# A change to a kernel

A Trainium2 kernel in Tile for eight cores. Each change is traced through the code before it is run; then its result is given, and at the end why.

## The inputs

From the reference program:

~~~python
kernel_name = 'mk_adaln_d1_jaxref_r4_22f9aa'
~~~

The reference program's inputs, by name, type and shape, before any split over the cores:

~~~text
L0_attn_x: bfloat16 [2, 1024, 512]
L0_attn_Wq: bfloat16 [512, 512]
L0_attn_Wk: bfloat16 [32, 512]
L0_attn_Wv: bfloat16 [32, 512]
L0_attn_Wo: bfloat16 [512, 512]
L0_attn_w_pre: bfloat16 [512]
L0_attn_w_qn: bfloat16 [32]
L0_attn_w_kn: bfloat16 [32]
L0_ffn_router_weight: bfloat16 [64, 512]
L0_ffn_e_bias: bfloat16 [64]
L0_ffn_w_gate: bfloat16 [64, 512, 176]
L0_ffn_w_up: bfloat16 [64, 512, 176]
L0_ffn_w_down: bfloat16 [64, 176, 512]
L0_ffn_sh_gate: bfloat16 [512, 176]
L0_ffn_sh_up: bfloat16 [512, 176]
L0_ffn_sh_down: bfloat16 [176, 512]
L0_c: bfloat16 [2, 512]
L0_wmod: bfloat16 [512, 3072]
~~~

## The kernel

This version passes the check below. Parts that the changes do not touch are left out, as marked.

~~~python
import numpy as np
import ml_dtypes
import concourse.bass as bass
from concourse import mybir
from concourse.libnrt import CoreAddress
from concourse.replica_groups import get_dma_mask_from_physical, logical_to_physical_core_id
BF = mybir.dt.bfloat16
F16 = mybir.dt.float16
F32 = mybir.dt.float32
I32 = mybir.dt.int32
AF = mybir.ActivationFunctionType
ALU = mybir.AluOpType
AX = mybir.AxisListType
GROUPS = [list(range(8))]
SYNC = mybir.DependencyInfo(mybir.DependencyClass.Sync, mybir.DependencyReason.DATA)
def input_shard_spec():
    return {
        "L0_attn_x": ("core_a", None, None),
        "L0_c": ("core_a", None),
        "L0_ffn_w_gate": (("core_a", "core_b", "hbm"), None, None),
        "L0_ffn_w_up": (("core_a", "core_b", "hbm"), None, None),
        "L0_ffn_w_down": (("core_a", "core_b", "hbm"), None, None),
    }
def _consts():
    p = np.arange(128)
    j, i2 = p // 16, p % 16
    eye = np.eye(128)
    blk = (p[:, None] // 32 == p[None, :] // 32) * 1.0
    l1 = (j[:, None] < j[None, :]) / 16.0
    bd = (j[:, None] == j[None, :]) / 16.0
    l2 = ((j[:, None] == j[None, :]) & (i2[:, None] < i2[None, :])) / 16.0
    ones = np.ones((128, 128))
    cb = np.concatenate([eye, blk, ones], 1).astype(ml_dtypes.bfloat16)
    cb2 = np.concatenate([l1, bd, l2, ones / 16.0, eye / 16.0, 256.0 * eye], 1).astype(ml_dtypes.bfloat16)
    sel = np.zeros((128, 8, 128))
    for bl in range(8):
        for a in range(16):
            sel[a * 8 + np.arange(8), bl, bl * 16 + a] = 1.0
    rid = np.zeros((128, 2, 4, 2))
    for r in range(4):
        for b in range(2):
            for m in range(2):
                rid[:, b, r, m] = (4 * b + r) * 256 + 2 * p + m + 1
    ridx = np.repeat(rid.reshape(128, 16, 1), 8, 2)
    dm = (p[:, None] % 8 == np.arange(8)[None, :]) * 1.0
    c16 = np.concatenate([sel.reshape(128, 1024), ridx.reshape(128, 128), dm], 1).astype(np.float16)
    c32 = eye.astype(np.float32)
    d = np.arange(32)
    inv = 1.0 / 10000.0 ** (np.arange(0, 32, 2, dtype=np.float32) / 32)
    o = np.arange(256)
    rope = np.zeros((4, 128, 2, 256), np.float32)
    mask = np.zeros((4, 4, 32, 160))
    c = np.arange(32)
    tq = np.zeros((4, 128, 2), np.float32)
    for r in range(4):
        tok = 128 * (o // 32) + 32 * r + o % 32
        ang = (tok[None, :].astype(np.float32) * inv[d % 16][:, None]).astype(np.float32)
        sgn = np.where(d < 16, -1.0, 1.0)[:, None]
        rope[r, :, 0] = np.tile(np.cos(ang), (4, 1))
        rope[r, :, 1] = np.tile(np.sin(ang) * sgn, (4, 1))
        mask[r, :, 0, :128] = p // 32 > r
        mask[r, :, 1:, 32 * r:32 * r + 32] = np.eye(32)[1:]
        mask[r, :, :, 128:] = -30000.0 * (c[:, None] > c[None, :])
        mask[r, :, 0, 128:] = -30000.0
        tq[r] = tok.reshape(2, 128).T
    key = np.ascontiguousarray(np.broadcast_to(np.arange(1024.0, dtype=np.float32), (128, 1024)))
    return cb, cb2, c16, c32, rope.reshape(4, 128, 512), mask.reshape(4, 128, 160).astype(ml_dtypes.bfloat16), tq, key
def kernel(tc, ins, outs):
    nc = tc.nc
    x_d, c_d = ins["L0_attn_x"], ins["L0_c"]
    out = outs[0]
    cb_n, cb2_n, c16_n, c32_n, rope_n, mask_n, tq_n, key_n = _consts()
    cb_d = nc.inline_tensor(cb_n, "cst_bf")
    cb2_d = nc.inline_tensor(cb2_n, "cst_bf2")
    c16_d = nc.inline_tensor(c16_n, "cst_f16")
    c32_d = nc.inline_tensor(c32_n, "cst_f32")
    rope_d = nc.inline_tensor(rope_n, "cst_rope")
    mask_d = nc.inline_tensor(mask_n, "cst_mask")
    tq_d = nc.inline_tensor(tq_n, "cst_tq")
    key_d = nc.inline_tensor(key_n, "cst_key")
    hall = nc.dram_tensor("hall", [2048, 512], BF)
    paccs = [nc.dram_tensor("pacc%d" % a, [2048, 512], BF) for a in range(1)]
    rowd = nc.dram_tensor("rowd", [12, 128], BF)
    rowg = nc.dram_tensor("rowg", [2, 4, 128], F32)
    V, S, T, G, SY = nc.vector, nc.scalar, nc.tensor, nc.gpsimd, nc.sync
    pid = nc.partition_id()
    rr = pid % 4
    bb = pid // 4
    def after(inst, dep):
        tc.add_manual_dep(inst.ins, dep.ins.name, SYNC, reason="start after")
        return inst
    S.preload_act_table_set("natural_log_exp_and_others")
    with tc.sbuf_pool(name="cst", bufs=1) as cp, tc.sbuf_pool(name="main", bufs=1) as mp:
        def ctile(shape, dt, name):
            return cp.tile(shape, dt, name=name)
        x_sb = ctile([128, 2, 512], BF, "x_sb")
        cbt = ctile([128, 3, 128], BF, "cbt")
        cbt2 = ctile([128, 6, 128], BF, "cbt2")
        rows = ctile([10, 128], BF, "rows")
        wq_sb = ctile([128, 4, 512], BF, "wq_sb")
        wkv_sb = ctile([32, 2, 512], BF, "wkv_sb")
        rope = ctile([128, 2, 256], F32, "rope")
        msk = ctile([128, 160], BF, "msk")
        ident32 = ctile([128, 128], F32, "ident32")
        c16 = ctile([128, 1160], F16, "c16")
        wo_sb = ctile([128, 4, 512], BF, "wo_sb")
        wr_sb = ctile([64, 512], BF, "wr_sb")
# ... lines 108 to 113 left out
        shd = ctile([88, 2, 512], BF, "shd")
        kb = ctile([128, 8, 4, 32], BF, "kb")
        vsb = ctile([128, 8, 32], BF, "vsb")
        qT = ctile([128, 4, 256], BF, "qT")
        oT = ctile([128, 4, 2, 128], BF, "oT")
        osq = ctile([128, 4, 2, 128], BF, "osq")
        woT = ctile([128, 4, 512], BF, "woT")
        wrP = ctile([128, 4, 2, 64], F32, "wrP")
        CL = ctile([128, 2, 64], F32, "CL")
# ... lines 123 to 134 left out
        sbb, cbb = cbsb[:, 0, :], cbsb[:, 1, :]
        ident, blk, ones = cbt[:, 0, :], cbt[:, 1, :], cbt[:, 2, :]
        selm = c16[:, 0:1024].rearrange("p (a b) -> p a b", a=8)
        ridx = c16[:, 1024:1152]
        dmask = c16[:, 1152:1160]
        ENG = {mybir.EngineType.PE, mybir.EngineType.Activation, mybir.EngineType.DVE, mybir.EngineType.Pool}
        with tc.psum_pool(name="psS", bufs=3) as sp, tc.psum_pool(name="psO", bufs=1) as op_, tc.manual_schedule(engines=ENG):
          with tc.sbuf_pool(name="w1", bufs=1) as wp, tc.sbuf_pool(name="w2", bufs=3) as wa:
            wmod = wp.tile([128, 4, 3072], BF, name="wmod")
            wmod_v = ins["L0_wmod"][:, :].rearrange("(k p) n -> p k n", p=128)
            xv = x_d[0, :, :].rearrange("(j r i m) f -> j r i (m f)", r=4, i=16, m=2)
            S.dma_start(out=rows[0:4, :], in_=c_d[0, :].rearrange("(k p) -> k p", p=128))
            SY.dma_start(out=x_sb[:].rearrange("p m f -> p (m f)"), in_=xv[:, bass.ds(rr, 1), :, :].rearrange("j a i f -> j (a i) f"))
            S.dma_start(out=cbt[:].rearrange("p a b -> p (a b)"), in_=cb_d[:, :])
            G.dma_start(out=rows[8:9, :].rearrange("o (a d) -> o a d", a=4), in_=ins["L0_attn_w_qn"][:].unsqueeze(0).unsqueeze(0).broadcast_to([1, 4, 32]))
# ... lines 150 to 155 left out
            S.dma_start(out=wq_sb[:], in_=ins["L0_attn_Wq"][:, :].rearrange("(o p) n -> p o n", p=128))
            SY.dma_start(out=rope[:].rearrange("p a b -> p (a b)"), in_=rope_d[bass.ds(rr, 1), :, :].rearrange("a p f -> (a p) f"))
            SY.dma_start(out=msk[:], in_=mask_d[bass.ds(rr, 1), :, :].rearrange("a p f -> (a p) f"))
            SY.dma_start(out=wmod[:, :, 1024:3072], in_=wmod_v[:, :, 1024:3072])
            def S_():
                return sp.tile([128, 2, 512], F32, name="S")
            def Sb_():
                return sp.tile([128, 2, 1024], BF, name="S")
            def O_(shape, dt=F32):
                return op_.tile(shape, dt, name="O")
            def M_(shape, dt=F32):
                return op_.tile(shape, dt, name="M")
            wz = wp.tile([128, 512], BF, name="wz")
            V.memset(wz[:].bitcast(I32), 0)
            warm_ps = [O_([128, 512])]
            def warm(n, cols=512):
                for _ in range(n):
                    T.matmul(warm_ps[0][:, 0:cols], wz[:, 0:128], wz[:, 0:cols], start=True, stop=True)
            eps_ln = ctile([128, 1], F32, "eps_ln")
            eps_rms = ctile([128, 1], F32, "eps_rms")
            ones32 = wp.tile([128, 128], F32, name="ones32")
            zt = wp.tile([128, 2048], BF, name="zt")
# ... lines 178 to 181 left out
            rT_ps = M_([128, 4], BF)
            T.transpose(rT_ps[:], rows[0:4, :], ident[0:4, 0:4])
            kps = Sb_()
            kpv = kps[:, 0, 0:256].rearrange("p (a k d) -> p a k d", a=2, k=4)
            for k in range(4):
                for a in range(2):
                    T.transpose(kpv[:, a, k, :], wkv_sb[:, a, 128 * k:128 * k + 128], ident[0:32, 0:32])
            warm(5)
            rT = wp.tile([128, 10], F32, name="rT")
            sil = wp.tile([128, 4], F32, name="sil")
            sc = wp.tile([128, 4, 2], BF, name="sc")
            wkv = wp.tile([128, 2, 4, 32], BF, name="wkv")
            V.tensor_copy(rT[:, 0:4], rT_ps[:])
            S.activation(sil[:], rT[:, 0:4], AF.Exp, scale=-1.0)
            V.tensor_scalar(sil[:], sil[:], 1.0, None, ALU.add)
            V.reciprocal(sil[:], sil[:])
            V.tensor_tensor(sil[:], sil[:], rT[:, 0:4], ALU.mult)
            V.tensor_copy(sc[:, :, 0], sil[:])
# ... lines 200 to 202 left out
            wkT = wp.tile([128, 4, 2, 128], BF, name="wkT")
# ... lines 204 to 209 left out
            st = wp.tile([128, 2, 6], F32, name="st")
            mv = wp.tile([128, 2, 2], F32, name="mv")
            rs = wp.tile([128, 2], F32, name="rs")
            xn = wp.tile([128, 2, 512], BF, name="xn")
            for m in range(2):
                V.bn_stats(st[:, m, :], x_sb[:, m, :])
            for m in range(2):
                V.bn_aggr(mv[:, m, :], st[:, m, :])
            S.activation(rs[:], mv[:, :, 1], AF.Ln, bias=eps_ln[:])
            S.activation(rs[:], rs[:], AF.Exp, scale=-0.5)
            for m in range(2):
                V.tensor_scalar(xn[:, m, :], x_sb[:, m, :], mv[:, m, 0:1], rs[:, m:m + 1], ALU.subtract, ALU.mult)
            def modT_mm(ps, cols, ks=range(4)):
                n = len(cols)
                for k in ks:
                    for c_ in range(n):
                        T.matmul(ps[:, c_, :], wmod[:, k, cols[c_]:cols[c_] + 128], sc[:, k, :], start=(k == 0 and c_ == 0), stop=(k == 3 and c_ == n - 1))
# ... lines 227 to 229 left out
            wqT = wp.tile([128, 4, 512], BF, name="wqT")
            wqR = wp.tile([128, 4, 512], BF, name="wqR")
            wqp = Sb_()
            def wq_tr(kh):
                for kk in range(2):
                    for oc in range(4):
                        T.transpose(wqp[:, kh, 512 * kk + 128 * oc:512 * kk + 128 * oc + 128], wq_sb[:, oc, 128 * (2 * kh + kk):128 * (2 * kh + kk) + 128], ident)
            def wq_ev(kh):
                S.copy(wqT[:, 2 * kh:2 * kh + 2, :].rearrange("p a b -> p (a b)"), wqp[:, kh, :])
            def wq_rot(kh):
                s4 = wqT[:, 2 * kh:2 * kh + 2, :].rearrange("p k (a h d) -> p (k a) h d", a=16, h=2)
                r4 = wqR[:, 2 * kh:2 * kh + 2, :].rearrange("p k (a h d) -> p (k a) h d", a=16, h=2)
                V.tensor_copy(r4[:, :, 0, :], s4[:, :, 1, :])
                V.tensor_copy(r4[:, :, 1, :], s4[:, :, 0, :])
            wq_tr(0)
            wq_ev(0)
            hps = Sb_()
            hv = hps[:].rearrange("p b (k m t) -> p (b k) m t", k=4, m=2)
            hvk = lambda k: hps[:, k // 2, 512 * (k % 2):512 * (k % 2) + 256].rearrange("p (m t) -> p m t", m=2)
            for k in range(4):
                for m in range(2):
                    T.transpose(hvk(k)[:, m, :], xn[:, m, 128 * k:128 * k + 128], ident)
            modT_mm(mA, colsA, (2, 3))
            V.tensor_reduce(modc[:, 0:8], mA[:], AX.X, ALU.add)
            V.tensor_scalar(modc[:, 4:8], modc[:, 4:8], 1.0, None, ALU.add)
            wq_tr(1)
            h1T = wp.tile([128, 4, 128, 2], BF, name="h1T")
# ... lines 257 to 271 left out
            sqk = wp.tile([128, 256], BF, name="sqk")
# ... lines 273 to 275 left out
            rstk = wp.tile([128, 256], F32, name="rstk")
            S.activation(rstk[:], ssk[:], AF.Ln, scale=1.0 / 32, bias=eps_rms[:])
            S.activation(rstk[:], rstk[:], AF.Exp, scale=-0.5)
            t1k = wp.tile([128, 256], F32, name="t1k")
            t2k = wp.tile([128, 256], F32, name="t2k")
# ... lines 281 to 285 left out
            wkq = wp.tile([128, 1], F32, name="wkq")
# ... lines 287 to 289 left out
            kT = wp.tile([128, 256], BF, name="kT")
            vT = wp.tile([32, 256], BF, name="vT")
# ... lines 292 to 296 left out
            kall = wp.tile([128, 8, 256], BF, name="kall")
            vall = wp.tile([32, 8, 256], BF, name="vall")
            qst = {}
            def q_mm(pr):
                qp = S_()
                for rot in range(2):
                    for gi in range(2):
                        for k in range(4):
                            T.matmul(qp[:, rot, 256 * gi:256 * gi + 256], (wqR if rot else wqT)[:, k, 128 * (2 * pr + gi):128 * (2 * pr + gi) + 128], h1[:, k, :], start=(k == 0), stop=(k == 3))
                qst[pr] = qp
            def q_act(pr):
                qp = qst[pr]
                sq = wp.tile([128, 512], BF, name="sqq")
# ... lines 310 to 312 left out
                rst = wp.tile([128, 512], F32, name="rstq")
                S.activation(rst[:], ss[:], AF.Ln, scale=1.0 / 32, bias=eps_rms[:])
                S.activation(rst[:], rst[:], AF.Exp, scale=-0.5)
                t1 = wp.tile([128, 2, 256], F32, name="t1q")
                t2 = wp.tile([128, 2, 256], F32, name="t2q")
# ... lines 318 to 320 left out
            def q_fin(pr, t1, t2, rst, E):
                E.tensor_tensor(t1[:], t1[:], t2[:], ALU.add)
                E.tensor_tensor(qT[:, 2 * pr:2 * pr + 2, :], t1[:], rst[:].rearrange("p (g o) -> p g o", g=2), ALU.mult)
# ... lines 324 to 331 left out
            vb = wp.tile([32, 8, 4, 32], BF, name="vb")
# ... lines 333 to 346 left out
            PIECES = (((0, 0), (1, 256), (7, 480)), ((2, 0), (3, 192), (4, 352)), ((5, 0), (6, 96)))
            WID = (512, 480, 160)
            steps = [(g, u, hp) for g in range(4) for u in range(3) for hp in range(2)]
            S_t, P_t, O_t = {}, {}, {}
            def emit_S(i):
                g, u, hp = steps[i]
                st_ = S_t[i] = S_()
                last = len(PIECES[u]) - 1
                for q, (jx, off) in enumerate(PIECES[u]):
                    n = 256 - 32 * jx
                    for hh in range(2):
                        hs = slice(64 * hp + 32 * hh, 64 * hp + 32 * hh + 32)
                        T.matmul(st_[:, hh, off:off + n], kb[hs, jx].rearrange("p r i -> p (r i)"), qT[hs, g, 32 * jx:256], start=(q == 0), stop=False)
                    for hh in range(2):
                        hs = slice(64 * hp + 32 * hh, 64 * hp + 32 * hh + 32)
                        T.matmul(st_[:, hh, off:off + 32], msk[hs, 0:128], msk[hs, 128:160], start=False, stop=(q == last))
            def emit_exp(i):
                g, u, hp = steps[i]
                pt = P_t[i] = wa.tile([128, 2, 512], BF, name="P", bufs=4)
                S.activation(pt[:, :, 0:WID[u]], S_t[i][:, :, 0:WID[u]], AF.Exp)
            def emit_PV(s_):
                g, u, _ = steps[2 * s_]
                if u == 0:
                    O_t[g] = O_([128, 2, 256])
                O = O_t[g]
                for w_i in range(2):
                    for (jx, off) in PIECES[u]:
                        n = 256 - 32 * jx
                        for h in range(4):
                            lt = vsb[:, jx, :] if w_i == 0 else ones[:, 0:32]
                            T.matmul(O[32 * h:32 * h + 32, w_i, 32 * jx:256], lt, P_t[2 * s_ + h // 2][:, h % 2, off:off + n], start=(jx == 0 and w_i == 0), stop=(jx == 6 and w_i == 1))
            oc_t = {}
            def norm_copy(g):
                oc_t[g] = wa.tile([128, 2, 256], F32, name="ocp")
                V.tensor_copy(oc_t[g][:], O_t[g][:])
            def norm_rec(g, q0, q1):
                V.reciprocal(oc_t[g][:, 1, 64 * q0:64 * q1], oc_t[g][:, 1, 64 * q0:64 * q1])
            def norm_fin(g):
                V.tensor_tensor(oT[:, g].rearrange("p m t -> p t m"), oc_t[g][:, 0, :].rearrange("p (t m) -> p t m", m=2), oc_t[g][:, 1, :].rearrange("p (t m) -> p t m", m=2), ALU.mult)
                G.tensor_tensor(osq[:, g], oT[:, g], oT[:, g], ALU.mult)
            colsB = [1536 + 128 * i for i in range(8)]
            colsG = [1024 + 128 * i for i in range(4)] + [2560 + 128 * i for i in range(4)]
            sg = wp.tile([128, 8], F32, name="sg")
            rsb_ = wp.tile([8, 128], BF, name="rsb_")
            rsg_ = wp.tile([8, 128], F32, name="rsg_")
            rsi_ = wp.tile([8, 128], F32, name="rsi_")
            wqk = wp.tile([128, 2], F32, name="wqk")
            wabb = wp.tile([128, 1], BF, name="wabb")
            fl = wp.tile([1, 2], F32, name="fl")
            fi = wp.tile([1, 1], I32, name="fi")
            hold = {}
            def f_modb():
                hold["b"] = M_([128, 8, 2])
                modT_mm(hold["b"], colsB)
            def g_modb():
                V.tensor_reduce(modc[:, 8:16], hold["b"][:], AX.X, ALU.add)
                V.tensor_scalar(modc[:, 12:16], modc[:, 12:16], 1.0, None, ALU.add)
            def f_modg():
                hold["g"] = M_([128, 8, 2])
                modT_mm(hold["g"], colsG)
            def g_modg():
                V.tensor_reduce(modg[:], hold["g"][:], AX.X, ALU.add)
                V.tensor_scalar(sg[:], modg[:], 0.0, 2.0, ALU.is_ge, ALU.mult)
                V.scalar_tensor_tensor(modg[:], modg[:], -1.0, modg[:], ALU.mult, ALU.max)
                V.tensor_scalar(modg[:], modg[:], 0.25, None, ALU.max)
                V.scalar_tensor_tensor(modg[:], sg[:], -1.0, modg[:], ALU.add, ALU.mult)
                for oc in range(4):
                    G.tensor_scalar(wo_sb[:, oc, :], wo_sb[:, oc, :], modg[:, oc:oc + 1], None, ALU.mult)
            def f_rows():
                hold["r"] = M_([8, 2, 128])
                T.transpose(hold["r"][0:8, 0, :], modc[:, 8:16], ident32[:])
                T.transpose(hold["r"][0:8, 1, :], modg[:], ident32[:])
            def g_rows():
                V.tensor_copy(rsb_[:], hold["r"][0:8, 0, :])
                V.tensor_copy(rsg_[:], hold["r"][0:8, 1, :])
                SY.dma_start(out=rowd[0:8, :], in_=rsb_[:])
                V.reciprocal(rsi_[:], rsg_[:])
                SY.dma_start(out=rowg[0], in_=rsg_[4:8, :])
                SY.dma_start(out=rowg[1], in_=rsi_[4:8, :])
                SY.dma_start(out=cbsb[:].rearrange("p a f -> p (a f)"), in_=rowd[0:8, :].rearrange("a f -> (a f)").partition_broadcast(128))
                SY.dma_start(out=gbb[:].rearrange("p a f -> p (a f)"), in_=rowg[:, :, :].rearrange("s a f -> (s a f)").partition_broadcast(128))
            def f_wo(k):
                hold[k] = M_([128, 512], BF)
                for oc in range(4):
                    T.transpose(hold[k][:, 128 * oc:128 * oc + 128], wo_sb[:, oc, 128 * k:128 * k + 128], ident)
            def g_wo(k):
                V.tensor_scalar(woT[:, k, :], hold[k][:], wpre[:, k:k + 1], None, ALU.mult)
            def f_wr():
                hold["wr"] = M_([128, 4, 64], BF)
                for k in range(4):
                    T.transpose(hold["wr"][:, k, :], wr_sb[:, 128 * k:128 * k + 128], ident[0:64, 0:64])
            def g_wr():
                V.tensor_tensor(wrP[:, :, 0, :], hold["wr"][:], modc[:, 12:16].unsqueeze(2).broadcast_to([128, 4, 64]), ALU.mult)
                V.tensor_tensor(wrP[:, :, 1, :], hold["wr"][:], modc[:, 8:12].unsqueeze(2).broadcast_to([128, 4, 64]), ALU.mult)
            def f_cl():
                hold["cl"] = M_([128, 128])
                for k in range(4):
                    T.matmul(hold["cl"][:], ones32[:], wrP[:, k].rearrange("p a e -> p (a e)"), start=(k == 0), stop=(k == 3))
            def g_cl():
                V.tensor_copy(CL[:].rearrange("p a e -> p (a e)"), hold["cl"][:])
            def f_guard():
                hold["wab"] = M_([1, 128])
                T.matmul(hold["wab"][:], wabb[:], ident, start=True, stop=True)
            def g_guard():
                V.tensor_reduce(fl[:, 0:1], hold["wab"][:], AX.X, ALU.max)
                V.tensor_scalar(fl[:, 0:1], fl[:, 0:1], 60.0, None, ALU.is_le)
                V.tensor_copy(fi[:], fl[:, 0:1])
            vps2 = {}
            def f_v():
                vps2[0] = M_([128, 8, 32], BF)
                for jx in range(8):
                    T.transpose(vps2[0][:, jx, :], vb[:, jx].rearrange("p r i -> p (r i)"), ident[0:32, 0:32])
            fill = [(f_guard, g_guard), (f_modb, g_modb), (f_modg, g_modg), (f_rows, g_rows), (f_wr, g_wr), (f_cl, g_cl)]
            fill += [(lambda k=k: f_wo(k), lambda k=k: g_wo(k)) for k in range(4)]
            emit_S(0)
            emit_S(1)
            f_v()
            V.tensor_copy(vsb[:], vps2[0][:])
            V.scalar_tensor_tensor(wqk[:, 0:1], wkq[:], -1.0, wkq[:], ALU.mult, ALU.max)
            V.tensor_scalar(wabb[:], wqk[:, 0:1], 32.3, 1e30, ALU.mult, ALU.min)
            G.memset(ones32[:], 1.0)
            G.memset(cneg[:], -15.0 / 32)
# ... lines 469 to 480 left out
                    if i + 2 < 24:
                        emit_S(i + 2)
                    if i == 1:
                        q1 = q_act(1)
                        q_fin(1, *q1, G)
                emit_PV(s_)
                if pend is not None:
                    pend()
                    pend = None
                if 1 <= s_ <= 10:
                    fill[s_ - 1][0]()
                    pend = fill[s_ - 1][1]
                if g > 0:
                    norm_rec(g - 1, 0, 2) if u == 0 else norm_rec(g - 1, 2, 4) if u == 1 else norm_fin(g - 1)
                if u == 2 and g < 3:
                    norm_copy(g)
                if s_ == 0:
                    for pacc in paccs:
                        for q in range(4):
                            after(SY.dma_start(out=pacc[512 * q:512 * q + 512, :].rearrange("(p a) f -> p (a f)", p=128), in_=zt[:]), kcopy)
                    for e in range(8):
                        after(SY.dma_start(out=wg[:, e], in_=ins["L0_ffn_w_gate"][e, :, :].rearrange("(p k) i -> p k i", p=128)), kcopy)
                        after(SY.dma_start(out=wu[:, e], in_=ins["L0_ffn_w_up"][e, :, :].rearrange("(p k) i -> p k i", p=128)), kcopy)
                        after(SY.dma_start(out=wd[:, e], in_=ins["L0_ffn_w_down"][e, :, :].rearrange("(c p) n -> p c n", p=88)), kcopy)
            safe = nc.values_load(fi[:], min_val=0, max_val=1)
            rec = wp.tile([128, 256], F32, name="rec")
            S.activation(rec[:], O_t[3][:, 1, :], AF.Ln)
            S.activation(rec[:], rec[:], AF.Exp, scale=-1.0)
            V.tensor_tensor(oT[:, 3].rearrange("p m t -> p t m"), O_t[3][:, 0, :].rearrange("p (t m) -> p t m", m=2), rec[:].rearrange("p (t m) -> p t m", m=2), ALU.mult)
            V.tensor_tensor(osq[:, 3], oT[:, 3], oT[:, 3], ALU.mult)
            yps = S_()
            ssp = M_([128, 2])
            def wo_mm():
                for g in range(4):
                    for m in range(2):
                        T.matmul(yps[:, m, :], oT[:, g, m, :], woT[:, g, :], start=(g == 0), stop=(g == 3))
                for m in range(2):
                    for g in range(4):
                        T.matmul(ssp[:, m:m + 1], osq[:, g, m, :], ones[:, 0:1], start=(g == 0), stop=(g == 3))
            wo_mm()
            with tc.If(safe < 1):
                with tc.sbuf_pool(name="wf", bufs=1) as wf:
                    tq = wf.tile([128, 2], F32, name="tq", bufs=1)
                    key = wf.tile([128, 1024], F32, name="key", bufs=1)
                    SY.dma_start(out=tq[:], in_=tq_d[bass.ds(rr, 1), :, :].rearrange("a p f -> (a p) f"))
                    SY.dma_start(out=key[:], in_=key_d[:, :])
                    for mt in range(2):
                        neg = wf.tile([128, 1024], F32, name="neg")
                        V.tensor_scalar(neg[:], key[:], tq[:, mt:mt + 1], -1e30, ALU.is_gt, ALU.mult)
                        for g in range(4):
                            of = O_([128, 128])
                            for h in range(4):
                                hs = slice(32 * h, 32 * h + 32)
                                sps = S_()
                                for half in range(2):
                                    T.matmul(sps[:, half, :], qT[hs, g, 128 * mt:128 * mt + 128], kb[hs, 4 * half:4 * half + 4].rearrange("p j r i -> p (j r i)"), start=True, stop=True)
                                sm_ = wf.tile([128, 1024], F32, name="sm_")
                                V.tensor_tensor(sm_[:], sps[:].rearrange("p a b -> p (a b)"), neg[:], ALU.add)
                                mxf = wf.tile([128, 1], F32, name="mxf")
                                V.tensor_reduce(mxf[:], sm_[:], AX.X, ALU.max)
                                V.tensor_scalar(mxf[:], mxf[:], -1.0, None, ALU.mult)
                                pe_ = sm_
                                su = wf.tile([128, 1], F32, name="su")
                                S.activation(pe_[:], sm_[:], AF.Exp, bias=mxf[:])
                                V.tensor_reduce(su[:], pe_[:], AX.X, ALU.add)
                                V.reciprocal(su[:], su[:])
                                pn = wf.tile([128, 1024], BF, name="pn")
                                V.tensor_scalar(pn[:], pe_[:], su[:], None, ALU.mult)
                                ptp = Sb_()
                                for jx in range(8):
                                    T.transpose(ptp[:, 0, 128 * jx:128 * jx + 128], pn[:, 128 * jx:128 * jx + 128], ident)
                                pts = wf.tile([128, 8, 128], BF, name="pts")
                                V.tensor_copy(pts[:].rearrange("p a b -> p (a b)"), ptp[:, 0, :])
                                for jx in range(8):
                                    T.matmul(of[hs, :], vsb[:, jx, :], pts[:, jx, :], start=(jx == 0), stop=(jx == 7))
                            V.tensor_copy(oT[:, g, :, 64 * mt:64 * mt + 64].rearrange("p m t -> p t m"), of[:].rearrange("p (t m) -> p t m", m=2))
                    for g in range(4):
                        V.tensor_tensor(osq[:, g], oT[:, g], oT[:, g], ALU.mult)
                    wo_mm()
          with tc.sbuf_pool(name="w3", bufs=1, reuse_waits="tile") as wp, tc.sbuf_pool(name="w4", bufs=3, reuse_waits="tile") as wa:
            r2 = wp.tile([128, 2], F32, name="r2")
            S.activation(r2[:], ssp[:], AF.Ln, scale=1.0 / 512, bias=eps_rms[:])
            S.activation(r2[:], r2[:], AF.Exp, scale=-0.5)
            st2 = wp.tile([128, 2, 6], F32, name="st2")
            mv2 = wp.tile([128, 2, 2], F32, name="mv2")
            rs2 = wp.tile([128, 2], F32, name="rs2")
            nm = wp.tile([128, 2], F32, name="nm")
            x2p = S_()
            x2T = wp.tile([128, 2, 4, 128], F32, name="x2T")
            lgp = O_([128, 2, 64])
            xnb = wp.tile([128, 2, 512], BF, name="xnb")
            for m in range(2):
                V.scalar_tensor_tensor(x2[:, m, :], yps[:, m, :], r2[:, m:m + 1], x_sb[:, m, :], ALU.mult, ALU.add)
                for k in range(4):
                    T.transpose(x2p[:, m, 128 * k:128 * k + 128], x2[:, m, 128 * k:128 * k + 128], ident32[:])
                S.copy(x2T[:, m].rearrange("p k t -> p (k t)"), x2p[:, m, :])
            for m in range(2):
                V.bn_stats(st2[:, m, :], x2[:, m, :])
            for m in range(2):
                V.bn_aggr(mv2[:, m, :], st2[:, m, :])
            S.activation(rs2[:], mv2[:, :, 1], AF.Ln, bias=eps_ln[:])
            S.activation(rs2[:], rs2[:], AF.Exp, scale=-0.5)
            for m in range(2):
                for k in range(4):
                    T.matmul(lgp[:, m, :], x2T[:, m, k, :], wrP[:, k, 0, :], start=(m == 0 and k == 0), stop=(m == 1 and k == 3))
            V.scalar_tensor_tensor(nm[:], mv2[:, :, 0], -1.0, rs2[:], ALU.mult, ALU.mult)
            lg = wp.tile([128, 2, 64], F32, name="lg")
            for m in range(2):
                S.activation(xnb[:, m, :], x2[:, m, :], AF.Identity, scale=rs2[:, m:m + 1], bias=nm[:, m:m + 1])
                V.scalar_tensor_tensor(lg[:, m, :], CL[:, 0, :], nm[:, m:m + 1], CL[:, 1, :], ALU.mult, ALU.add)
            for m in range(2):
                V.scalar_tensor_tensor(lg[:, m, :], lgp[:, m, :], rs2[:, m:m + 1], lg[:, m, :], ALU.mult, ALU.add)
            sc_ = wp.tile([128, 2, 64], F32, name="sc_")
            scf = wp.tile([128, 2, 64], F32, name="scf")
            S.activation(sc_[:], lg[:], AF.Exp, scale=-1.0)
            S.activation(sc_[:], sc_[:], AF.Ln, bias=1.0)
            S.activation(sc_[:], sc_[:], AF.Exp, scale=-1.0)
            V.tensor_tensor(h2r[:], xnb[:], cbb.unsqueeze(1).broadcast_to([128, 2, 512]), ALU.mult)
            V.tensor_tensor(h2r[:], h2r[:], sbb.unsqueeze(1).broadcast_to([128, 2, 512]), ALU.add)
            cch = tc.collective(replica_groups=GROUPS, shared_outs=[hall[:, :]], sems=1, stream="h")
            with cch as cc:
                inc = cc.remote_dma_broadcast_einops(hall[:, :].rearrange("(r p m) f -> p r (m f)", r=8, m=2), h2r[:].rearrange("p m f -> p (m f)"), remote_sem=cc.sems[0], repeat="R p f -> S p R f")
                G.tensor_scalar(scf[:], sc_[:], 1e-30, None, ALU.max)
                sb_ = wp.tile([128, 2, 64], F32, name="sb_")
                V.tensor_tensor(sb_[:], sc_[:], ebias[:].unsqueeze(1).broadcast_to([128, 2, 64]), ALU.add)
                s8 = sb_[:].rearrange("p m (g e) -> p (m g) e", e=8)
                h4 = wp.tile([128, 16, 4], F32, name="h4")
                l4 = wp.tile([128, 16, 4], F32, name="l4")
                cd = wp.tile([128, 16, 10], F32, name="cd")
                V.tensor_tensor(h4[:], s8[:, :, 0:4], s8[:, :, 4:8], ALU.max)
                V.tensor_tensor(l4[:], s8[:, :, 0:4], s8[:, :, 4:8], ALU.min)
                V.tensor_tensor(cd[:, :, 0:2], h4[:, :, 0:2], h4[:, :, 2:4], ALU.add)
                V.tensor_tensor(cd[:, :, 2:4], h4[:, :, 0:4:2], h4[:, :, 1:4:2], ALU.add)
                V.tensor_tensor(cd[:, :, 4:5], h4[:, :, 0:1], h4[:, :, 3:4], ALU.add)
                V.tensor_tensor(cd[:, :, 5:6], h4[:, :, 1:2], h4[:, :, 2:3], ALU.add)
                V.tensor_tensor(cd[:, :, 6:10], h4[:], l4[:], ALU.add)
                gs = wp.tile([128, 2, 8], F32, name="gs")
                V.tensor_reduce(gs[:].rearrange("p m g -> p (m g)"), cd[:], AX.X, ALU.max)
                gm = wp.tile([128, 2, 8], F32, name="gm")
                g4 = wp.tile([128, 2, 8], F32, name="g4")
                gr = wp.tile([128, 2, 8], F32, name="gr")
                mk = wp.tile([128, 2, 64], F32, name="mk")
                mx = wp.tile([128, 2, 8], F32, name="mx")
                rp = wp.tile([128, 2, 64], F32, name="rp")
                wts = wp.tile([128, 2, 64], F32, name="wts")
                sm = wp.tile([128, 2], F32, name="sm")
                wtb = wp.tile([128, 2, 64], BF, name="wtb")
                for m in range(2):
                    V.max(gm[:, m, :], gs[:, m, :])
                V.tensor_copy(g4[:], gm[:, :, 0:4].unsqueeze(2).broadcast_to([128, 2, 2, 4]).rearrange("p m a b -> p m (a b)")) if False else V.memset(g4[:], -3e38)
                V.tensor_copy(g4[:, :, 0:4], gm[:, :, 0:4])
                for m in range(2):
                    V.match_replace(gr[:, m, :], g4[:, m, :], gs[:, m, :], -1e30)
                V.scalar_tensor_tensor(mk[:].rearrange("p m (g e) -> p (m g) e", e=8), gr[:].rearrange("p m g -> p (m g)").unsqueeze(2).broadcast_to([128, 16, 8]), -1e30, s8, ALU.is_equal, ALU.mult)
                for m in range(2):
                    V.max(mx[:, m, :], mk[:, m, :])
                for m in range(2):
                    V.match_replace(rp[:, m, :], mx[:, m, :], mk[:, m, :], -1e30)
                V.scalar_tensor_tensor(wts[:], rp[:], -1e30, scf[:], ALU.is_equal, ALU.mult)
                V.tensor_reduce(sm[:], wts[:], AX.X, ALU.add)
                V.tensor_scalar(sm[:], sm[:], 1e-20, 0.4, ALU.add, ALU.mult)
                V.reciprocal(sm[:], sm[:])
                for m in range(2):
                    V.tensor_scalar(wtb[:, m, :], wts[:, m, :], sm[:, m:m + 1], None, ALU.mult)
                h2p = Sb_()
                h2Tb = wp.tile([128, 4, 2, 128], BF, name="h2Tb")
                for k in range(4):
                    for m in range(2):
                        T.transpose(h2p[:, 0, 256 * k + 128 * m:256 * k + 128 * m + 128], h2r[:, m, 128 * k:128 * k + 128], ident)
                S.copy(h2Tb[:].rearrange("p k m t -> p (k m t)"), h2p[:, 0, :])
                cc.wait_inc(cc.sems[0], inc, acquire=[hall[:, :]])
            def gu_mm(rhs, g_w, u_w):
                gu = S_()
                for i_, w in enumerate((g_w, u_w)):
                    for c in range(2):
                        for k in range(4):
                            T.matmul(gu[0:88, i_, 256 * c:256 * c + 256], w[:, k, 88 * c:88 * c + 88], rhs[:, k, :], start=(k == 0), stop=(k == 3))
                return gu
            def act_mul(gu):
                sl = wa.tile([88, 512], F32, name="sl")
                S.activation(sl[:], gu[0:88, 0, :], AF.Silu)
                aT = wa.tile([88, 2, 256], BF, name="aT")
                V.tensor_tensor(aT[:].rearrange("p c t -> p (c t)"), sl[:], gu[0:88, 1, :], ALU.mult)
                return aT
            def down(aT, d_w):
                y = S_()
                for h in range(2):
                    for c in range(2):
                        T.matmul(y[:, h, :], aT[:, c, 128 * h:128 * h + 128], d_w[:, c, :], start=(c == 0), stop=(c == 1))
                return y
            gu = gu_mm(h2Tb[:].rearrange("p k m t -> p k (m t)"), shg, shu)
            with tc.collective(replica_groups=GROUPS, shared_outs=[wt_all[:]], sems=1, stream="w") as cc:
                inc = cc.remote_dma_broadcast_einops(wt_all[:].rearrange("p r m e -> p r (m e)"), wtb[:].rearrange("p m e -> p (m e)"), remote_sem=cc.sems[0], repeat="R p f -> S p R f")
                shaT = act_mul(gu)
                cc.wait_inc(cc.sems[0], inc, acquire=[wt_all[:]])
            wsel = wt_all[:, :, :, bass.ds(pid * 8, 8)]
            se = wp.tile([128, 2, 4, 2, 8], BF, name="se")
            Sm = wp.tile([128, 2, 4, 8], BF, name="Sm")
            w16 = wp.tile([128, 8, 2, 8], F16, name="w16")
            V.tensor_scalar(se[:].rearrange("p b r m e -> p (b r) m e"), wsel, 0.0, None, ALU.is_gt)
            V.tensor_tensor(Sm[:], se[:, :, :, 0, :], se[:, :, :, 1, :], ALU.add)
            V.tensor_copy(w16[:], wsel)
            pp = M_([128, 2, 4, 2, 8])
            pf = pp[:].rearrange("p b r m e -> p (b r m e)")
            T.matmul(pf, ident, cneg[:], start=True, stop=False)
            T.matmul(pf, cbt2[:, 5, :], se[:].rearrange("p b r m e -> p (b r m e)"), start=False, stop=False)
            for m in range(2):
# ... lines 688 to 695 left out
                T.matmul(o_, cbt2[:, 2, :], Sm[:], start=False, stop=False)
            T.matmul(pp[:, :, :, 1, :], cbt2[:, 4, :], se[:, :, :, 0, :], start=False, stop=True)
            MAG = 1.5 * 2.0 ** 23
            bq = wp.tile([128, 128], F16, name="bq")
            aq = wp.tile([128, 128], F16, name="aq")
            V.tensor_scalar(bq[:], pf, MAG, MAG, ALU.add, ALU.subtract)
            V.tensor_tensor(aq[:], pf, bq[:], ALU.subtract)
            abv = wp.tile([128, 4, 2048], F16, name="big")
            a4 = lambda v: abv[:, v, :].rearrange("p (t a e) -> p t a e", t=16, a=16)
            A, B = a4(0), a4(1)
            BV = abv[:, 2:4, :].rearrange("p v (t a e) -> p v t a e", t=16, a=16)
# ... lines 707 to 711 left out
            V.tensor_tensor(A, bc(aq[:]), cc_(cA[:]), ALU.is_equal)
            tps = O_([128, 32, 8])
            for t in range(16):
                T.matmul(tps[:], A[:, t].rearrange("p a e -> p (a e)"), BV[:, :, t].rearrange("p v b e -> p v (b e)"), start=(t == 0), stop=(t == 15))
            M2 = wp.tile([128, 32, 8], F16, name="M2")
# ... lines 717 to 719 left out
            for bl in range(8):
                T.matmul(ups[:].rearrange("p v h e -> p (v h) e"), selm[:, bl, :], M2v[:, :, bl, :], start=(bl == 0), stop=(bl == 7))
            V.tensor_scalar(gix[:], ups[:, 0], -1.0, None, ALU.add)
            V.tensor_copy(wsl[:], ups[:, 1])
            def gather(e):
                for h in range(2):
                    G.indirect_dma_start(out=xg[:, 2 * e + h, :], out_offset=None, in_=hall[:, :], in_offset=bass.IndirectOffsetOnAxis(ap=gix[:, h, e:e + 1], axis=0), bounds_check=2047, oob_is_err=False)
            xT_t, gu_t, xp_t = {}, {}, {}
            def xpose(e):
                xps = (O_ if e % 2 else M_)([128, 4, 2, 128], BF)
                for h in range(2):
                    xv_ = xg[:, 2 * e + h, :].rearrange("p (q k) -> p k q", k=4)
                    for k in range(4):
                        T.transpose(xps[:, k, h, :], xv_[:, k, :], ident)
                xp_t[e] = xps
            def xcopy(e):
                xT_t[e] = wa.tile([128, 4, 256], BF, name="xT")
                V.tensor_copy(xT_t[e][:], xp_t[e][:].rearrange("p k h t -> p k (h t)"))
            prev = [[], []]
            def chain(e):
                return 0
            def finish(e, y):
                cur = []
                pacc = paccs[chain(e)]
                for h in range(2):
                    ys = wa.tile([128, 512], BF, name="ys%d" % h)
# ... lines 746 to 759 left out
            acc = wp.tile([128, 2, 512], F32, name="acc")
            oall = wp.tile([128, 2, 8, 512], BF, name="oall")
            G.memset(oall[:].bitcast(I32), 0)
            acch = wp.tile([128, 2, 2, 512], BF, name="acch")
            def shared_acc():
                V.tensor_tensor(acc[:], x2[:], gbb[:, 1, :].unsqueeze(1).broadcast_to([128, 2, 512]), ALU.mult)
                V.tensor_tensor(acc[:], shy[:], acc[:], ALU.add)
                V.tensor_copy(acch[:, 0], acc[:])
                V.tensor_tensor(acch[:, 1], acc[:], acch[:, 0], ALU.subtract)
# ... lines 769 to 774 left out
            rcv = wp.tile([128, 2, 8, 512], BF, name="big")
            fin = wp.tile([128, 2, 512], BF, name="fin")
# ... lines 777 to 779 left out
            def expert(e):
                aT = act_mul(gu_t[e])
                if e + 2 < 8:
                    xpose(e + 2)
                if e + 1 < 8:
                    gu_t[e + 1] = gu_mm(xT_t[e + 1], wg[:, e + 1], wu[:, e + 1])
                if e + 2 < 8:
                    xcopy(e + 2)
                y = down(aT, wd[:, e])
                if e + 5 < 8:
                    gather(e + 5)
                finish(e, y)
            def a2a(cc, a, m):
                incs[a, m] = cc.remote_dma_broadcast_einops(rcv[:, 2 * a + m], pv[a][m], remote_sem=cc.sems[m], rearrange="R (S p) f -> S p R f")
            def a2a_sum(cc, a, m):
                cc.wait_inc(cc.sems[m], incs[a, m], acquire=[rcv[:, 2 * a + m]])
                for R in range(8):
                    T.matmul(fps[m][:, 0, :], ident, rcv[:, 2 * a + m, R, :], start=False, stop=(R == 7))
# ... lines 798 to 827 left out
~~~

## The check

Each version is built for the chip and then run in the instruction-level simulator with its race detector on. The run must end, and the outputs must be finite and agree with the reference within bounds. A version can fail by a data race, a semaphore race, a deadlock, NaN or inf, wrong values, a read of memory that it has not written, or a refusal by the build. The simulator fills memory that was never written with NaN and refuses most reads of bytes that still belong to an earlier tile. Tile gives a tile its slot at its first write; tiles of one tag take their slots in the order in which the code first writes them, while other ready work may be reordered; a deadlock over slots is found when the kernel is built.

## Change 1, to the kernel above

~~~diff
--- before.py
+++ after.py
@@ -51,7 +51,7 @@
     rope = np.zeros((4, 128, 2, 256), np.float32)
     mask = np.zeros((4, 4, 32, 160))
     c = np.arange(32)
-    tq = np.zeros((4, 128, 2), np.float32)
+    tq = np.zeros((4, 128, 8), np.float32)
     for r in range(4):
         tok = 128 * (o // 32) + 32 * r + o % 32
         ang = (tok[None, :].astype(np.float32) * inv[d % 16][:, None]).astype(np.float32)
@@ -62,7 +62,7 @@
         mask[r, :, 1:, 32 * r:32 * r + 32] = np.eye(32)[1:]
         mask[r, :, :, 128:] = -30000.0 * (c[:, None] > c[None, :])
         mask[r, :, 0, 128:] = -30000.0
-        tq[r] = tok.reshape(2, 128).T
+        tq[r] = np.tile(tok.reshape(2, 128).T, (1, 4))
     key = np.ascontiguousarray(np.broadcast_to(np.arange(1024.0, dtype=np.float32), (128, 1024)))
     return cb, cb2, c16, c32, rope.reshape(4, 128, 512), mask.reshape(4, 128, 160).astype(ml_dtypes.bfloat16), tq, key
 def kernel(tc, ins, outs):
@@ -520,40 +520,41 @@
             wo_mm()
             with tc.If(safe < 1):
                 with tc.sbuf_pool(name="wf", bufs=1) as wf:
-                    tq = wf.tile([128, 2], F32, name="tq", bufs=1)
+                    tq = wf.tile([128, 8], F32, name="tq", bufs=1)
                     key = wf.tile([128, 1024], F32, name="key", bufs=1)
+                    ofb = wf.tile([128, 4, 2, 128], BF, name="ofb", bufs=1)
                     SY.dma_start(out=tq[:], in_=tq_d[bass.ds(rr, 1), :, :].rearrange("a p f -> (a p) f"))
                     SY.dma_start(out=key[:], in_=key_d[:, :])
-                    for mt in range(2):
+                    sps, ptp, of = S_(), Sb_(), O_([128, 128])
+                    with tc.For_i(0, 8, 1) as it:
                         neg = wf.tile([128, 1024], F32, name="neg")
-                        V.tensor_scalar(neg[:], key[:], tq[:, mt:mt + 1], -1e30, ALU.is_gt, ALU.mult)
-                        for g in range(4):
-                            of = O_([128, 128])
-                            for h in range(4):
-                                hs = slice(32 * h, 32 * h + 32)
-                                sps = S_()
-                                for half in range(2):
-                                    T.matmul(sps[:, half, :], qT[hs, g, 128 * mt:128 * mt + 128], kb[hs, 4 * half:4 * half + 4].rearrange("p j r i -> p (j r i)"), start=True, stop=True)
-                                sm_ = wf.tile([128, 1024], F32, name="sm_")
-                                V.tensor_tensor(sm_[:], sps[:].rearrange("p a b -> p (a b)"), neg[:], ALU.add)
-                                mxf = wf.tile([128, 1], F32, name="mxf")
-                                V.tensor_reduce(mxf[:], sm_[:], AX.X, ALU.max)
-                                V.tensor_scalar(mxf[:], mxf[:], -1.0, None, ALU.mult)
-                                pe_ = sm_
-                                su = wf.tile([128, 1], F32, name="su")
-                                S.activation(pe_[:], sm_[:], AF.Exp, bias=mxf[:])
-                                V.tensor_reduce(su[:], pe_[:], AX.X, ALU.add)
-                                V.reciprocal(su[:], su[:])
-                                pn = wf.tile([128, 1024], BF, name="pn")
-                                V.tensor_scalar(pn[:], pe_[:], su[:], None, ALU.mult)
-                                ptp = Sb_()
-                                for jx in range(8):
-                                    T.transpose(ptp[:, 0, 128 * jx:128 * jx + 128], pn[:, 128 * jx:128 * jx + 128], ident)
-                                pts = wf.tile([128, 8, 128], BF, name="pts")
-                                V.tensor_copy(pts[:].rearrange("p a b -> p (a b)"), ptp[:, 0, :])
-                                for jx in range(8):
-                                    T.matmul(of[hs, :], vsb[:, jx, :], pts[:, jx, :], start=(jx == 0), stop=(jx == 7))
-                            V.tensor_copy(oT[:, g, :, 64 * mt:64 * mt + 64].rearrange("p m t -> p t m"), of[:].rearrange("p (t m) -> p t m", m=2))
+                        V.tensor_scalar(neg[:], key[:], tq[:, bass.ds(it, 1)], -1e30, ALU.is_gt, ALU.mult)
+                        qf = wf.tile([128, 128], BF, name="qf")
+                        V.tensor_copy(qf[:], qT[:].rearrange("p g t -> p (g t)")[:, bass.ds(it * 128, 128)])
+                        for h in range(4):
+                            hs = slice(32 * h, 32 * h + 32)
+                            for half in range(2):
+                                T.matmul(sps[:, half, :], qf[hs], kb[hs, 4 * half:4 * half + 4].rearrange("p j r i -> p (j r i)"), start=True, stop=True)
+                            sm_ = wf.tile([128, 1024], F32, name="sm_")
+                            V.tensor_tensor(sm_[:], sps[:].rearrange("p a b -> p (a b)"), neg[:], ALU.add)
+                            mxf = wf.tile([128, 1], F32, name="mxf")
+                            V.tensor_reduce(mxf[:], sm_[:], AX.X, ALU.max)
+                            V.tensor_scalar(mxf[:], mxf[:], -1.0, None, ALU.mult)
+                            su = wf.tile([128, 1], F32, name="su")
+                            S.activation(sm_[:], sm_[:], AF.Exp, bias=mxf[:])
+                            V.tensor_reduce(su[:], sm_[:], AX.X, ALU.add)
+                            V.reciprocal(su[:], su[:])
+                            pn = wa.tile([128, 2, 512], BF, name="P", bufs=4)[:].rearrange("p a b -> p (a b)")
+                            V.tensor_scalar(pn, sm_[:], su[:], None, ALU.mult)
+                            for jx in range(8):
+                                T.transpose(ptp[:, 0, 128 * jx:128 * jx + 128], pn[:, 128 * jx:128 * jx + 128], ident)
+                            pts = wa.tile([128, 2, 512], BF, name="P", bufs=4)[:].rearrange("p a (b c) -> p (a b) c", c=128)
+                            V.tensor_copy(pts, ptp[:, 0, :].rearrange("p (a b) -> p a b", b=128))
+                            for jx in range(8):
+                                T.matmul(of[hs, :], vsb[:, jx, :], pts[:, jx, :], start=(jx == 0), stop=(jx == 7))
+                        V.tensor_copy(ofb[:].rearrange("p g a t -> p (g a t)")[:, bass.ds(it * 128, 128)], of[:])
+                    for g in range(4):
+                        V.tensor_copy(oT[:, g].rearrange("p m (a t) -> p a t m", a=2), ofb[:, g].rearrange("p a (t m) -> p a t m", m=2))
                     for g in range(4):
                         V.tensor_tensor(osq[:, g], oT[:, g], oT[:, g], ALU.mult)
                     wo_mm()
~~~

### Trace

1. The diff, hunk by hunk.
   - `_consts`: `tq` widens from `(4, 128, 2)` to `(4, 128, 8)`, filled by `np.tile(tok.reshape(2, 128).T, (1, 4))`.
   - The fallback under `tc.If(safe < 1)`: tile `tq` becomes `[128, 8]`, and a new tile `ofb` [128, 4, 2, 128] bf16 appears.
   - `sps`, `ptp` (tag `S`) and `of` (tag `O`) are each made once, ahead of `tc.For_i(0, 8, 1)`.
   - The unrolled `mt`/`g` loops become one dynamic loop over `it`. It has dynamic slices of `tq`, `qT` and `ofb`, plus a new tile `qf`.
   - `pn` and `pts` move from pool `wf` to tag `P` (bufs=4) of pool `wa`.
   - After the loop, four copies carry `ofb` into `oT`.

2. Does each trip read the right mask column? `tq[r]` has shape (128, 8), and column `it` equals column `it % 2` of the old array. The old nest used `mt` with `g`; `qT` [128, 4, 256] flattened as `(g t)` at `it * 128` gives g = it // 2, mt = it % 2.
   - Trip 0: column 0, elements 0..127 (g 0, mt 0).
   - Trip 1: column 1, elements 128..255 (g 0, mt 1).
   - Trip 5: column 5 = old column 1, elements 640..767 (g 2, mt 1).
   - Trip 7: column 7 = old column 1, elements 896..1023, the last of 1024.

   No slice leaves its tile. The DMA source `tq_d[bass.ds(rr, 1), :, :]` is 1 x 128 x 8, matching the 128 x 8 destination. The indices agree.

3. Does the layout survive the detour through `ofb`? Trip `it` writes `ofb` flat at `it * 128`, i.e. `ofb[:, g, mt, :]`. The final copy views `ofb[:, g]` as `p a (t m) -> p a t m` with m=2, and `oT[:, g]` as `p m (a t) -> p a t m` with a=2, t=64. For g 2, mt 1, column 7: t = 3, m = 1, so the value lands in `oT[:, 2, 1, 64 + 3]`. The old line wrote `oT[:, g, :, 64 * mt:64 * mt + 64]` with `(t m)`, giving m 1, t 64 + 3. The element is the same. Both round fp32 PSUM to bf16 once, and every byte of `ofb` is written over the eight trips before being read.

4. Can the PSUM slots run out? An `S` tile is 4 KiB per partition, two banks; three slots take six banks, and `O` and `M` one each, eight in all. At the If, `yps` holds one `S` slot because it is read later by `x2[:, m, :]`. `sps` and `ptp` need the other two. The last two score tiles were read by `emit_exp(22)` and `emit_exp(23)`, which precede the last `emit_PV`, so their slots are free. `of` needs `O`; the holder `O_t[3]` has its last read in the `V.tensor_tensor(oT[:, 3]...)` line before `wo_mm()`. After the If, `x2p = S_()` needs one of the loop's slots, and no code after the loop accesses `sps` or `ptp`. The order `yps`, `sps`, `ptp`, `x2p` asks for no slot held by a later user.

5. Does reusing one `sps` for all heads break anything? Head 0: two matmuls write banks 0 and 1 of `sps`, then `V.tensor_tensor(sm_...)` reads both. Head 1 writes the same banks from row tile 32. Two TensorE row tiles in one bank at once would be the PSUM hazard in the Trainium skill's PSUM page. The vector read of head 0 lies between them, however: it needs head 0's matmuls complete, and head 1's write is a write-after-read that Tile orders on it. The same holds for `ptp`: eight transposes, one copy to `pts`, then the next head. Each head's transposes fill columns 0..1023, one 2 KiB bank, and the copy reads just that bank. Closed.

6. `of`: head h writes partitions 32h..32h+31, `start=(jx == 0)`. Per the Trainium skill's PSUM page the clear covers the bank on the written quadrant alone, so head 1's start leaves head 0's sums intact. Four heads cover 128 partitions, and then the copy reads `of[:]`. Trip 1 overwrites `of` after that read: the default loop edge is a full barrier with drain, so trip 0's vector copy is finished.

7. Tag `P`: each trip makes 4 x 2 = 8 tiles over 4 slots. Head 0 takes slots 0 and 1, head 1 slots 2 and 3; head 2's `pn` reuses slot 0 after head 0's transposes have read it. Every tile's last reader precedes the next use in program order on PE. The attention `P_t` tiles were last read by the final `emit_PV`, ahead of the If. Shape [128, 2, 512] bf16 is 2048 bytes, matching the tag; `(a b)` gives 1024 columns, and `p a (b c) -> p (a b) c` gives 8 x 128. Pool `w2` is still open at the If.

8. Space: `wf` loses `pn` and `pts` (4096 bytes) and gains `ofb` (2048), `qf` (256) and a small growth of `tq`, so it shrinks.

9. Operand legality. Matmul operands stay static: `qf[hs]` and `kb[hs, ...]` both start at partition 32h, with the same 32 rows. Dynamic offsets appear only on VectorE: `qT` as an input, `ofb` as an output in SBUF, and `tq[:, bass.ds(it, 1)]` as a pointer scalar. Passing code already has dynamic VectorE inputs in `wsel`; a register-held pointer scalar has no twin in the printed lines, and the Trainium skill does not say whether it is encodable. `qf` [128, 128] bf16 is written whole before the four heads read it. This remains the least proven operand.

10. Does the loop inside the If upset semaphores or waits? The loads of `tq` and `key` precede the loop, and `neg` reads both, a dependency Tile tracks. Each back edge drains, barriers and resets. The condition `safe` is loaded before, so all engines take the same branch. No collective or remote write is open here; `cch` starts later. The expert weight loads on SY may still be in flight, but they write `wg`, `wu` and `wd`, which the loop does not touch.

11. After the loop: four copies write `oT`, `osq` is recomputed, and `wo_mm()` restarts both groups. The first `wo_mm` read `oT` on PE, and those reads precede the vector writes by tracked dependency.

12. Weighing: indices, layout, slots, banks and tags all close. The riskiest new access is the dynamic pointer scalar `tq[:, bass.ds(it, 1)]`. Its bounds close by `For_i(0, 8, 1)` over the eight columns of `tq`, while its encoding is unconfirmed. Behind it stands the dynamic loop nested in an If under a manual schedule, which a build could refuse. No printed line shows a failure, so a pass is the forecast.

Verdict before the run: it passes the check (chance of passing: 70 in 100).

### Result

The version passed the check.

## Why change 1 passed

A near version deadlocked:

~~~text
concourse.bass_interp.DeadlockException: Deadlock detected!
Tile S_1316 (needed by I-1299, BassTileLoopBlock from kernel.py::528) is waiting for a slot of tag 'S' (without tag= or offset=, a tile's tag is its name) of pool 'psS' (bufs=3); only 1 of that tag's slots is held (by S_1272), but this control-flow block can't start until as many are free as its body uses.
If the tiles on a line above must be live at the same time, raise bufs= for their tag or give some of them another tag.
Core 0, ins I-1449, InstTensorCopy from kernel.py::559 deadlocked waiting for instruction I-1448, InstTensorCopy from kernel.py::557 to complete in instruction I-1449
[cut]
~~~

From that version to this one:

~~~diff
--- before.py
+++ after.py
@@ -526,4 +526,5 @@
                     SY.dma_start(out=tq[:], in_=tq_d[bass.ds(rr, 1), :, :].rearrange("a p f -> (a p) f"))
                     SY.dma_start(out=key[:], in_=key_d[:, :])
+                    sps, ptp, of = S_(), Sb_(), O_([128, 128])
                     with tc.For_i(0, 8, 1) as it:
                         neg = wf.tile([128, 1024], F32, name="neg")
@@ -531,8 +532,6 @@
                         qf = wf.tile([128, 128], BF, name="qf")
                         V.tensor_copy(qf[:], qT[:].rearrange("p g t -> p (g t)")[:, bass.ds(it * 128, 128)])
-                        of = O_([128, 128])
                         for h in range(4):
                             hs = slice(32 * h, 32 * h + 32)
-                            sps = S_()
                             for half in range(2):
                                 T.matmul(sps[:, half, :], qf[hs], kb[hs, 4 * half:4 * half + 4].rearrange("p j r i -> p (j r i)"), start=True, stop=True)
@@ -548,5 +547,4 @@
                             pn = wa.tile([128, 2, 512], BF, name="P", bufs=4)[:].rearrange("p a b -> p (a b)")
                             V.tensor_scalar(pn, sm_[:], su[:], None, ALU.mult)
-                            ptp = Sb_()
                             for jx in range(8):
                                 T.transpose(ptp[:, 0, 128 * jx:128 * jx + 128], pn[:, 128 * jx:128 * jx + 128], ident)
~~~

The place where it could most easily have broken is PSUM slot allocation around the new dynamic loop. Pool `psS` has `bufs=3`, and `yps = S_()` still holds a slot across the If, since `x2[:, m, :]` is computed from it afterwards. That leaves two.

The rule comes from the near version's message: a control-flow block "can't start until as many are free as its body uses". In that version `sps = S_()` and `ptp = Sb_()` stood inside `tc.For_i(0, 8, 1)`, made anew for each of four heads, so the body named eight tiles of tag `S`. The message says only one slot was held, by S_1272 (likely `yps`), and the `BassTileLoopBlock` still waited. With one of three slots held, two were free and did not suffice, so the body's demand was three, the tag's full count, which can never be free while `yps` lives; the message does not print that number, but its count of held slots implies it.

In the passing version the line `sps, ptp, of = S_(), Sb_(), O_([128, 128])` stands before the loop. The body then makes no tile of tag `S` or `O`; it writes two `S` tiles, the same two for every head and trip. Their first writes, at which Tile grants the slots, still stand in the body, but they need only two slots, and one plus two fits in three. Reuse across heads is ordered by the tracked dependencies: `V.tensor_tensor(sm_[:], ...)` reads `sps`, and the copy to `pts` reads `ptp`, before the next head writes.

On a chip. No chip run of this version is shown, and a pass in the simulator leaves that open.

The trace in hindsight. Step 4 decided it: `yps` plus `sps` and `ptp` fills three slots. It counted slots correctly but did not state the block rule.

Step 7's "Every tile's last reader precedes the next use in program order on PE" is false: the next use of a `P` slot is a VectorE write, `V.tensor_scalar(pn, ...)` or `V.tensor_copy(pts, ...)`; Tile's slot wait on the PE readers orders it.

Step 9 left the encoding of `tq[:, bass.ds(it, 1)]` open, and step 12 the loop nested in an If; the pass shows the build accepts both. Whether the data make the run enter the fallback is not printed.

To carry over. When an unrolled loop becomes a Tile dynamic loop, count the tiles of each tag that its body uses, at most the tag's full count, against the slots left by tiles that are live across the block and that its body does not use; a tile made once before the loop and rewritten throughout needs one slot, while a tile made anew for each head adds to the body's demand, up to the tag's full count.
